# A change to a kernel

A Trainium2 kernel in raw Bass. Each change is traced through the code before it is run; then its result is given, and at the end why.

## The inputs

The reference program's inputs, by name, type and shape:

~~~text
x: float32 [16, 56, 128]
ctx_1024: float32 [16, 1500, 128]
mask_BxSxS2_if1: int32 [16, 56, 1500]
g_xattn: float32 [1]
g_ffn: float32 [1]
L0_xattn_qw: float32 [128, 128]
L0_xattn_qb: float32 [128]
L0_xattn_kw: float32 [128, 128]
L0_xattn_kb: float32 [128]
L0_xattn_vw: float32 [128, 128]
L0_xattn_vb: float32 [128]
L0_xattn_ow: float32 [128, 128]
L0_xattn_ob: float32 [128]
L0_ffn_gate_w: float32 [128, 8]
L0_ffn_bias: float32 [8]
L0_ffn_up_w: float32 [8, 128, 512]
L0_ffn_up_b: float32 [8, 512]
L0_ffn_down_w: float32 [8, 512, 128]
L0_ffn_down_b: float32 [8, 128]
L0_ffn_sw_up: float32 [128, 512]
L0_ffn_sb_up: float32 [512]
L0_ffn_sw_down: float32 [512, 128]
L0_ffn_sb_down: float32 [128]
~~~

## The kernel

This version passes the check below. Parts that the changes do not touch are left out, as marked.

~~~python
from contextlib import ExitStack
import numpy as np
import concourse.bass as bass
from concourse import mybir
ALU = mybir.AluOpType
ACT = mybir.ActivationFunctionType
F32 = mybir.dt.float32
F16 = mybir.dt.float16
I32 = mybir.dt.int32
AX = mybir.AxisListType
P = 128
B, S, D, H = 16, 56, 128, 16
DH = D // H
NK = 1500
KT = 12
KLAST = NK - (KT - 1) * P
PAIRS = H // 2
QW = 2 * S
HQ = H * S
RT = HQ // P
TOK = B * S
TT = TOK // P
MROW = 64
ONEROW = 96
QSPLIT = ONEROW - MROW
NR = S + 1
ROWS = MROW + NR
NCH = 3
CH = 512
VW = 2 * DH + 1
V_SCALE = 16.0
P_SCALE = 256.0
WIN = 4
H0 = [min(P * t // S, H - WIN) for t in range(RT)]
BIG = 32768.0
E = 8
NE = E + 1
HID = 4 * D
HC = HID // P
EPS = 1e-5
HALF = TOK // 2
def constants():
    row = np.arange(HQ).reshape(RT, P)
    head, query = row // S, row % S
    pick = (query[:, :, None] == np.arange(S)).transpose(1, 0, 2).astype(np.float32)
    own = (head[:, :, None] == (np.array(H0)[:, None] + np.arange(WIN))[:, None, :])
    own = np.repeat(own.transpose(1, 0, 2)[..., None], DH, axis=3).reshape(P, RT, WIN * DH)
    skip = np.insert(np.eye(S, dtype=np.float32), QSPLIT, 0.0, axis=0)
    onehot = np.tile(skip.astype(np.float16) * np.float16(BIG), (1, 2 * PAIRS))
    rank = np.tile(np.arange(E, 0, -1, dtype=np.float32), (P, TT))
# ... lines 51 to 58 left out
def flamingo_kernel(nc, d, out):
    with ExitStack() as ctx:
        def sb(name, shape, dt=F32):
            return ctx.enter_context(nc.sbuf_tensor(name, shape, dt))
        def sem(name):
            return ctx.enter_context(nc.semaphore(name))
# ... lines 65 to 84 left out
        q_hi = sb("q_hi", [64, 2, 4 * QW], F16)
        mask_raw = sb("mask_raw", [P, 2, NK], I32)
        mask_abs = sb("mask_abs", [P, 1])
        any_key = sb("any_key", [P, 1])
        fill = sb("fill", [P, 1])
        mask_add = sb("mask_add", [P, NK], F16)
        ctx_raw = sb("ctx_raw", [P, 2, KT, D])
        ctxT = sb("ctxT", [P, NK])
        k_hi = sb("k_hi", [P, NK], F16)
        k_lo = sb("k_lo", [P, NK], F16)
        keys = sb("keys", [P, 2, PAIRS, NK], F16)
        qrs = sb("qrs", [P, 2, PAIRS, 2, S], F16)
        ones_row = sb("ones_row", [1, NK], F16)
        q_stage = sb("q_stage", [P, PAIRS, 2, S], F16)
        v_ext = sb("v_ext", [P, 2, KT, H, VW], F16)
        pv_sum = sb("pv_sum", [P, RT * WIN, DH])
        p_hi = sb("p_hi", [P, 3, HQ], F16)
        p_lo = sb("p_lo", [P, 3, HQ], F16)
        p_scale = sb("p_scale", [P, 1])
        lo_row = sb("lo_row", [64, 1])
        max_part = sb("max_part", [QW, PAIRS, NCH])
        neg_max = sb("neg_max", [QW, PAIRS])
        probs = sb("probs", [P, 3, HQ])
        recip = sb("recip", [P, RT])
        normed = sb("normed", [P, RT, WIN * DH])
        blocks = sb("blocks", [P, RT, D])
        attnT = sb("attnT", [P, TOK])
        x_tok = sb("x_tok", [P, TT, D])
        o_bias = sb("o_bias", [P, D])
        gate_w = sb("gate_w", [P, E])
        gate_b = sb("gate_b", [P, E])
        up_b_raw = sb("up_b_raw", [NE * HC, P])
        up_bias = sb("up_bias", [P, NE * HC])
        down_b = sb("down_b", [NE, D])
        up_w = sb("up_w", [P, 2, HID])
        down_w = sb("down_w", [P, 2, HC, D])
        ln_stat = sb("ln_stat", [P, TT, 6])
        ln_mv = sb("ln_mv", [P, TT, 2])
        ln_rstd = sb("ln_rstd", [P, TT])
        xn = sb("xn", [P, TT, D])
        xnT = lnT[:, 0:TOK]
        score = sb("score", [P, TT, E])
        topv = sb("topv", [P, 2, TT])
        pick1 = sb("pick1", [P, TT, E])
        pick2 = sb("pick2", [P, TT, E])
        tmp = sb("tmp", [P, TT, E])
        tmpv = sb("tmpv", [P, TT])
        route = sb("route", [P, NE, TT])
        routeT = sb("routeT", [NE, TOK])
        acc = sb("acc", [P, TT, D])
        hidden = keys[:, :, :, :].rearrange("p u a k -> p (u a k)").bitcast(F32)[:, 0:2 * HC * TOK]\
            .rearrange("p (u c t) -> p u c t", u=2, c=HC)
        k_dram = nc.dram_tensor("k_dram", (2, P, NK), F16, kind="Internal").ap()
        ring = ctx.enter_context(nc.psum_tensor("ring", [P, 3, 512], F32))
        st = ctx.enter_context(nc.psum_tensor("st", [P, 2, 2, 512], F32))
        pv = ctx.enter_context(nc.psum_tensor("pv", [P, 512], F32))
        pv_win = pv[:, 0:RT * WIN * VW].rearrange("p (t h w) -> p t h w", t=RT, h=WIN)
        names = """
        consts_loaded weights_loaded x_loaded k_spilled ones_set
        w_turned w_copied stats_done rstd_var rstd_done ln_done ln_turned ln_copied q_made q_stored
        ctx_turned ctx_copied k_made k_hi_stored k_lo_stored v_made v_stored
        mask_abs_done any_done mask_ready onehot_placed q_blanked q_spread q_hi_done q_built blocks_zeroed v_hi_stored p_hi_done p_lo_done sums_read ones_placed
        q_moved scored max_read max_merged max_turned max_copied
        st_made exps_done pv_done recip_done normed_done blocks_done attn_made attn_stored dve_step
        ffn_consts gates_tanh projected x1_step x1_done ffn_var ffn_ln_done xn_turned xn_copied bias_turned
        bias_copied gate_made score_raw score_done route_step route_done route_turned route_copied
        bias_mixed acc_ready up_made hidden_done down_made mixed out_step out_ready out_stored
        """.split()
        s = {n: sem("s_" + n) for n in names}
        ctx_loaded = [sem(f"s_ctx_loaded{u}") for u in range(2)]
        mask_loaded = [sem(f"s_mask_loaded{u}") for u in range(2)]
        up_loaded = [sem(f"s_up_loaded{u}") for u in range(2)]
        down_loaded = [sem(f"s_down_loaded{u}") for u in range(2)]
        def turn(k, u):
            return k - u + 2
        keys_placed = [sem(f"s_keys_placed{c}") for c in range(NCH)]
        block = ctx.enter_context(nc.Block())
        mr = slice(MROW, ROWS)
        QA, QB = slice(MROW, ONEROW), slice(ONEROW + 1, ROWS)
        def known(k, below):
            return isinstance(k, int) and k < below
        def tile_keys(j):
            return P if j < KT - 1 else KLAST
        def chunk(c):
            return slice(c * CH, min((c + 1) * CH, NK))
        S_PER_STEP = [1, 2, 2, 2, 2, 2, 3, 3, 3, 2, 2, 0]
        STEPS, done = [], 0
        for j, count in enumerate(S_PER_STEP):
            STEPS.append({2: [("V", 0), ("V", 1), ("V", 2)], 3: [("T", 0), ("T", 1), ("T", 2)],
                          4: [("K", 0), ("K", 1), ("K", 2)], 5: [("A", 0)],
                          KT - 1: [("M", 0), ("M", 1), None]}.get(j, [])
                         + [("S", done + i) for i in range(count)])
            done += count
        Q_STEP = 7
        STEPS[Q_STEP][1:1] = [("Q", 0), ("Q", 1)]
        ORDER = [slot for step in STEPS for slot in step]
        assert done == PAIRS * NCH and len(ORDER) % 3 == 0
        RING = {slot: i % 3 for i, slot in enumerate(ORDER) if slot}
        KIND = {"V": (1, NCH, "v_stored"), "T": (2, NCH, "ctx_copied"), "K": (2, NCH, "k_lo_stored"),
                "Q": (2, 2, "q_built"), "A": (-1, 1, "attn_stored"), "S": (1, PAIRS * NCH, "max_read"),
                "M": (1, 2, "max_copied")}
        def present(slot, k):
            off = KIND[slot[0]][0]
            return not isinstance(k, int) or 0 <= k + off < B
        def ring_free(pe, k, slot):
            i = ORDER.index(slot)
            while True:
                i -= 3
                if i < 0:
                    i, k = i + len(ORDER), k - 1
                if known(k, -2):
                    return
                if ORDER[i] and present(ORDER[i], k):
                    off, count, name = KIND[ORDER[i][0]]
                    pe.wait_ge(s[name], count * (k + off) + ORDER[i][1] + 1)
                    return
        def sp_load_batch(sp, n):
            k, u = n
            src = d["ctx"][bass.ds(k, 1), :, :]
            sp.dma_start(ctx_raw[:, u, 0:KT - 1, :],
                         src[:, 0:(KT - 1) * P, :].rearrange("b (t p) d -> p (b t) d", p=P)).then_inc(ctx_loaded[u], 16)
            sp.dma_start(ctx_raw[0:KLAST, u, KT - 1, :],
                         src[:, (KT - 1) * P:NK, :].rearrange("b p d -> p (b d)")).then_inc(ctx_loaded[u], 16)
            msk = d["mask"][bass.ds(k, 1), :, :].rearrange("b q k -> q (b k)")
            sp.dma_start(mask_raw[QA, u, :], msk[0:QSPLIT, :]).then_inc(mask_loaded[u], 16)
            sp.dma_start(mask_raw[QB, u, :], msk[QSPLIT:S, :]).then_inc(mask_loaded[u], 16)
        def sp_place(sp, n, c):
            k, u = n
            if not known(k, 2):
                sp.wait_ge(s["st_made"], KT * (k - 2) + 4 * (c + 1))
            for rows in (QA, QB):
                nq = rows.stop - rows.start
                sp.dma_start(keys[rows, u, :, chunk(c)],
                             mask_add[rows, chunk(c)].unsqueeze(1).to_broadcast([nq, PAIRS, chunk(c).stop - c * CH]))\
                    .then_inc(keys_placed[c], 16)
            if c == 0:
                sp.wait_ge(s["k_spilled"], 32 * (k + 1))
            for r in range(4):
                sp.dma_start(keys[16 * r:16 * r + 16, u, :, chunk(c)],
                             k_dram[r % 2, :, chunk(c)].rearrange("(p i) k -> i p k", i=16))\
                    .then_inc(keys_placed[c], 16)
        def sp_unit(sp, b):
            k, u = b
            n = (k + 2, u)
            if not known(k, -2) and not (isinstance(k, int) and k + 2 >= B):
                sp.wait_ge(s["k_lo_stored"], NCH * (k + 3))
                sp.dma_start(k_dram[0], k_hi[:, :]).then_inc(s["k_spilled"], 16)
                sp.dma_start(k_dram[1], k_lo[:, :]).then_inc(s["k_spilled"], 16)
                if not (isinstance(k, int) and (k + 3 >= B or k + 3 < 2)):
                    sp_load_batch(sp, (k + 3, 1 - u))
                for c in range(NCH):
                    sp_place(sp, n, c)
        def pe_ctx_turn(pe, b, c):
            k, u = b
            ring_free(pe, k, ("T", c))
            if c == 0:
                pe.wait_ge(ctx_loaded[u], 16 * turn(k + 2, u))
            for i in range(4):
                j = 4 * c + i
                m = tile_keys(j)
                mm = nc.tensor.transpose(ring[:, RING[("T", c)], i * P:i * P + m],
                                         ctx_raw[0:m, u, j, :], ident[0:m, 0:m])
            mm.then_inc(s["ctx_turned"], 1)
        def pe_k(pe, b, c):
            k, u = b
            ring_free(pe, k, ("K", c))
            pe.wait_ge(s["ctx_copied"], NCH * (k + 2) + c + 1)
            w = chunk(c).stop - c * CH
            nc.tensor.matmul(ring[:, RING[("K", c)], 0:w], w_t[:, 1, :], ctxT[:, chunk(c)],
                             start=True, stop=True).then_inc(s["k_made"], 1)
        def pe_v(pe, b, c):
            k, u = b
            ring_free(pe, k, ("V", c))
            for i in range(4):
                j = 4 * c + i
                m = tile_keys(j)
                mm = nc.tensor.matmul(ring[0:m, RING[("V", c)], i * P:(i + 1) * P], ctxT[:, j * P:j * P + m],
                                      w_t[:, 2, :], start=True, stop=True)
            mm.then_inc(s["v_made"], 1)
        def pe_q_waits(pe, b):
            for g in range(2):
                ring_free(pe, b[0], ("Q", g))
            pe.wait_ge(s["q_blanked"], 2 * (b[0] + 3))
        def pe_q(pe, b, g):
            bank = ring[0:64, RING[("Q", g)], 0:4 * QW].rearrange("r (p h q) -> r p h q", p=4, h=2)
            for i in range(4):
                for h in range(2):
                    mm = nc.tensor.matmul(bank[:, i, h, :], q_any[mr, 4 * g + i, h, :, :].rearrange("q r d -> q (r d)"),
                                          skip[mr, :], start=True, stop=True)
            mm.then_inc(s["q_spread"], 1)
        def pe_score(pe, b, m):
            k, u = b
            c, p = divmod(m, PAIRS)
            w = chunk(c).stop - c * CH
            ring_free(pe, k, ("S", m))
            if m == 0:
                pe.wait_ge(s["q_moved"], k + 2)
            if p == 0:
                pe.wait_ge(keys_placed[c], 96 * (k + 2))
            nc.tensor.matmul(ring[0:QW, RING[("S", m)], 0:w],
                             qrs[0:ROWS, 1 - u, p, :, :].rearrange("r h q -> r (h q)"),
                             keys[0:ROWS, 1 - u, p, chunk(c)], start=True, stop=True).then_inc(s["scored"], 1)
        def pe_max_row(pe, b, g):
            k, u = b
            ring_free(pe, k, ("M", g))
            if g == 0:
                pe.wait_ge(s["max_merged"], k + 2)
            for i in range(4):
                mm = nc.tensor.matmul(ring[ONEROW:ONEROW + 1, RING[("M", g)], i * QW:(i + 1) * QW],
                                      neg_max[:, 4 * g + i:4 * g + i + 1], ident[0:QW, 0:QW], start=True, stop=True)
            mm.then_inc(s["max_turned"], 1)
        def pe_scores_t(pe, b, j):
            k, u = b
            m = tile_keys(j)
            if j == 0:
                pe.wait_ge(s["max_copied"], 2 * (k + 1))
            if j >= 2 or not known(k, 1):
                pe.wait_ge(s["p_hi_done"], KT * k + j - 1)
            for p in range(PAIRS):
                mm = nc.tensor.matmul(st[0:m, j % 2, p // 4, QW * (p % 4):QW * (p % 4 + 1)],
                                      keys[0:ROWS, u, p, j * P:j * P + m],
                                      qrs[0:ROWS, u, p, :, :].rearrange("r h q -> r (h q)"),
                                      start=True, stop=True)
            mm.then_inc(s["st_made"], 1)
        def pe_pv(pe, b, j):
            k, u = b
            m = tile_keys(j)
            pe.wait_ge(s["p_lo_done"], KT * k + j + 1)
            if j == 0:
                pe.wait_ge(s["v_stored"], NCH * (k + 1))
                if not known(k, 1):
                    pe.wait_ge(s["sums_read"], k)
            for t in range(RT):
                for part in (p_hi, p_lo):
                    mm = nc.tensor.matmul(pv_win[:, t, :, :].rearrange("p h w -> p (h w)"),
                                          part[0:m, j % 3, t * P:(t + 1) * P],
                                          v_ext[0:m, u, j, H0[t]:H0[t] + WIN, :].rearrange("p h w -> p (h w)"),
                                          start=(j == 0 and t == 0 and part is p_hi),
                                          stop=(j == KT - 1 and part is p_lo), skip_group_check=True)
            mm.then_inc(s["pv_done"], 1)
        def pe_attn(pe, b):
            k, u = b
            if known(-k if isinstance(k, int) else k, -B + 1):
                pe.wait_ge(s["attn_stored"], B - 1)
            else:
                ring_free(pe, k, ("A", 0))
            pe.wait_ge(s["blocks_done"], k)
            for t in range(RT):
                mm = nc.tensor.matmul(ring[:, RING[("A", 0)], 0:S], blocks[:, t, :], pick[:, t, :],
                                      start=(t == 0), stop=(t == RT - 1))
            mm.then_inc(s["attn_made"], 1)
        PE_SLOT = {"T": pe_ctx_turn, "K": pe_k, "V": pe_v, "S": pe_score, "M": pe_max_row,
                   "Q": pe_q, "A": lambda pe, b, c: pe_attn(pe, b)}
        def attends(k):
            return not isinstance(k, int) or k >= 0
        LAG = 2
        def pe_unit(pe, b):
            k, u = b
            for j in range(KT):
                if j == Q_STEP and present(("Q", 0), k):
                    pe_q_waits(pe, b)
                for slot in STEPS[j]:
                    if slot and slot[0] != "M" and present(slot, k):
                        PE_SLOT[slot[0]](pe, b, slot[1])
                if attends(k):
                    pe_scores_t(pe, b, j)
                if j >= LAG and attends(k):
                    pe_pv(pe, b, j - LAG)
                if j < LAG and attends(k - 1) and not known(k, 1):
                    pe_pv(pe, (k - 1, 1 - u), KT - LAG + j)
            for g in range(2):
                if present(("M", g), k):
                    pe_max_row(pe, b, g)
        def act_ctx(act, b, c):
            k, u = b
            act.wait_ge(s["ctx_turned"], NCH * (k + 2) + c + 1)
            if c == 0 and not known(k, -1):
                act.wait_ge(s["v_made"], NCH * (k + 2))
            w = chunk(c).stop - c * CH
            nc.scalar.activation(ctxT[:, chunk(c)], ring[:, RING[("T", c)], 0:w],
                                 ACT.Copy).then_inc(s["ctx_copied"], 1)
        def act_k_hi(act, b, c):
            k, u = b
            act.wait_ge(s["k_made"], NCH * (k + 2) + c + 1)
            if c == 0 and not known(k, -1):
                for x in keys_placed:
                    act.wait_ge(x, 96 * (k + 2))
            w = chunk(c).stop - c * CH
            nc.scalar.activation(k_hi[:, chunk(c)], ring[:, RING[("K", c)], 0:w], ACT.Identity,
                                 bias=k_bias[:, 0:1]).then_inc(s["k_hi_stored"], 1)
        def v_parts(b, c):
            v = 1 - b[1]
            src = ring[:, RING[("V", c)], :].rearrange("p (n w) -> p n w", w=DH)
            full = 4 if c < NCH - 1 else 3
            dst = v_ext[:, v, 4 * c:4 * c + full, :, :].rearrange("p i h w -> p (i h) w")
            out_ = [(src[:, 0:full * H, :], dst)]
            if c == NCH - 1:
                out_.append((src[0:KLAST, 3 * H:4 * H, :], v_ext[0:KLAST, v, KT - 1, :, :]))
            return out_
        def act_v(act, b, c):
            k, u = b
            act.wait_ge(s["v_made"], NCH * (k + 1) + c + 1)
            if c == 0 and not known(k, 1):
                act.wait_ge(s["pv_done"], KT * k)
            for src, dst in v_parts(b, c):
                op = nc.scalar.activation(dst[:, :, 0:DH], src, ACT.Copy, scale=V_SCALE)
            op.then_inc(s["v_hi_stored"], 1)
        def act_query(act, b):
            k, u = b
            act.wait_ge(s["any_done"], 2 * (k + 3))
            if not known(k, -1):
                act.wait_ge(s["q_spread"], 2 * (k + 2))
            for h in range(2):
                nc.scalar.activation(q_any[mr, :, h, :, h * DH:(h + 1) * DH],
                                     q_all[mr, bass.ds(k + 2, 1), :].rearrange("q b (p d) -> q (b p) d", p=PAIRS)
                                     [:, :, h * DH:(h + 1) * DH].unsqueeze(2).to_broadcast([NR, PAIRS, 4, DH]),
                                     ACT.Copy, scale=any_key[mr, 0:1]).then_inc(s["q_blanked"], 1)
        def act_q_hi(act, b, g):
            k, u = b
            act.wait_ge(s["q_spread"], 2 * (k + 2) + g + 1)
            if not known(k, -1):
                act.wait_ge(s["q_built"], 2 * (k + 1) + g + 1)
            nc.scalar.activation(q_hi[:, g, :], ring[0:64, RING[("Q", g)], 0:4 * QW], ACT.Copy,
                                 scale=lo_row[:, 0:1]).then_inc(s["q_hi_done"], 1)
        def act_attn(act, b):
            k, u = b
            act.wait_ge(s["attn_made"], k)
            nc.scalar.activation(attnT[:, bass.ds((k - 1) * S, S)], ring[:, RING[("A", 0)], 0:S], ACT.Identity,
                                 bias=v_bias[:, 0:1]).then_inc(s["attn_stored"], 1)
        def act_max_row(act, b, g):
            k, u = b
            act.wait_ge(s["max_turned"], 2 * (k + 1) + g + 1)
            nc.scalar.activation(qrs[ONEROW:ONEROW + 1, 1 - u, 4 * g:4 * g + 4, :, :].rearrange("r p h q -> r (p h q)"),
                                 ring[ONEROW:ONEROW + 1, RING[("M", g)], 0:4 * QW],
                                 ACT.Copy).then_inc(s["max_copied"], 1)
        def act_exp(act, b, j):
            k, u = b
            m = tile_keys(j)
            act.wait_ge(s["st_made"], KT * k + j + 1)
            if j >= 3 or not known(k, 1):
                act.wait_ge(s["pv_done"], KT * k + j - 2)
            for dst, what in ((probs, "exps_done"), (p_hi, "p_hi_done")):
                nc.scalar.activation(dst[0:m, j % 3, :].rearrange("p (h c) -> p h c", h=2),
                                     st[0:m, j % 2, :, 0:HQ // 2], ACT.Exp, bias=p_scale[0:m, 0:1])\
                    .then_inc(s[what], 1)
        ACT_SLOT = {"T": act_ctx, "K": act_k_hi, "V": act_v,
                    "Q": act_q_hi, "A": lambda act, b, c: act_attn(act, b)}
        def act_unit(act, b):
            k, u = b
            for j in range(KT):
                if j == Q_STEP - 1 and present(("Q", 0), k):
                    act_query(act, b)
                for slot in STEPS[j]:
                    if slot and slot[0] in ACT_SLOT and present(slot, k):
                        ACT_SLOT[slot[0]](act, b, slot[1])
                if attends(k):
                    act_exp(act, b, j)
            for g in range(2):
                if present(("M", g), k):
                    act_max_row(act, b, g)
        def dve_mask(dve, b):
            k, u = b
            dve.wait_ge(mask_loaded[u], 16 * turn(k + 2, u))
            nc.vector.tensor_reduce(mask_abs[mr, :], mask_raw[mr, u, :], AX.X, ALU.max,
                                    apply_absolute_value=True).then_inc(s["mask_abs_done"], 1)
            dve.wait_ge(s["mask_abs_done"], k + 3)
            if not known(k, -1):
                dve.wait_ge(s["q_blanked"], 2 * (k + 2))
                dve.wait_ge(s["onehot_placed"], k + 2)
            nc.vector.tensor_scalar(any_key[mr, :], mask_abs[mr, :], 0.0, None,
                                    ALU.is_gt).then_inc(s["any_done"], 1)
            dve.wait_ge(s["any_done"], 2 * (k + 2) + 1)
            nc.vector.tensor_scalar(fill[mr, :], any_key[mr, :], -BIG, None, ALU.mult).then_inc(s["any_done"], 1)
            dve.wait_ge(s["any_done"], 2 * (k + 2) + 2)
            if not known(k, -1):
                for x in keys_placed:
                    dve.wait_ge(x, 96 * (k + 2))
            nc.vector.tensor_scalar(mask_add[mr, :], mask_raw[mr, u, :], 0.0, fill[mr, 0:1],
                                    ALU.is_equal, ALU.mult).then_inc(s["mask_ready"], 1)
        def dve_k_lo(dve, b, c):
            k, u = b
            dve.wait_ge(s["k_hi_stored"], NCH * (k + 2) + c + 1)
            w = chunk(c).stop - c * CH
            nc.vector.scalar_tensor_tensor(out=k_lo[:, chunk(c)], in0=ring[:, RING[("K", c)], 0:w],
                                           scalar=k_bias[:, 0:1], in1=k_hi[:, chunk(c)],
                                           op0=ALU.add, op1=ALU.subtract).then_inc(s["k_lo_stored"], 1)
        def dve_v_lo(dve, b, c):
            k, u = b
            dve.wait_ge(s["v_hi_stored"], NCH * (k + 1) + c + 1)
            for src, dst in v_parts(b, c):
                op = nc.vector.scalar_tensor_tensor(out=dst[:, :, DH:2 * DH], in0=src, scalar=V_SCALE,
                                                    in1=dst[:, :, 0:DH], op0=ALU.mult, op1=ALU.subtract)
            op.then_inc(s["v_stored"], 1)
        def dve_q(dve, b, g):
            k, u = b
            dve.wait_ge(s["q_hi_done"], 2 * (k + 2) + g + 1)
            if g == 0 and not known(k, -1):
                dve.wait_ge(s["q_moved"], k + 2)
            nc.vector.tensor_tensor(q_stage[0:64, 4 * g:4 * g + 4, :, :].rearrange("r p h q -> r (p h q)"),
                                    ring[0:64, RING[("Q", g)], 0:4 * QW], q_hi[:, g, :],
                                    ALU.subtract).then_inc(s["q_built"], 1)
        def dve_move_q(dve, b):
            k, u = b
            dve.wait_ge(s["q_built"], 2 * (k + 2))
            dve.wait_ge(s["onehot_placed"], k + 2)
            if not known(k, 1):
                dve.wait_ge(s["st_made"], KT * k)
            nc.vector.tensor_copy(qrs[0:ROWS, 1 - u, :, :, :].rearrange("r p h q -> r (p h q)"),
                                  q_stage[0:ROWS, :, :, :].rearrange("r p h q -> r (p h q)"))\
                .then_inc(s["q_moved"], 1)
        def dve_max(dve, b, m):
            k, u = b
            c, p = divmod(m, PAIRS)
            w = chunk(c).stop - c * CH
            dve.wait_ge(s["scored"], PAIRS * NCH * (k + 1) + m + 1)
            nc.vector.tensor_reduce(max_part[:, p, c:c + 1], ring[0:QW, RING[("S", m)], 0:w], AX.X,
                                    ALU.max).then_inc(s["max_read"], 1)
        def dve_merge_max(dve, b):
            k, u = b
            dve.wait_ge(s["max_read"], PAIRS * NCH * (k + 2))
            if not known(k, 0):
                dve.wait_ge(s["max_turned"], 2 * (k + 1))
            nc.vector.tensor_reduce(neg_max[:, :], max_part[:, :, :], AX.X, ALU.max,
                                    negate=True).then_inc(s["max_merged"], 1)
        def dve_norm(dve, b):
            k, u = b
            dve.wait_ge(s["pv_done"], KT * k)
            nc.vector.reciprocal(recip[:, :], pv_win[:, :, WIN - 1, VW - 1:VW]).then_inc(s["recip_done"], 1)
            nc.vector.tensor_reduce(pv_sum[:, :, :].rearrange("p n w -> p (n w)"),
                                    pv_win[:, :, :, 0:2 * DH].rearrange("p t h (v w) -> p (t h) w v", v=2),
                                    AX.X, ALU.add).then_inc(s["sums_read"], 1)
            dve.wait_ge(s["recip_done"], k)
            dve.wait_ge(s["sums_read"], k)
            if not known(k, 2):
                dve.wait_ge(s["blocks_done"], k - 1)
            nc.vector.tensor_tensor(normed[:, :, :].rearrange("p t (h w) -> p t h w", h=WIN),
                                    pv_sum[:, :, :].rearrange("p (t h) w -> p t h w", t=RT),
                                    recip[:, :].unsqueeze(2).unsqueeze(3).to_broadcast([P, RT, WIN, DH]),
                                    ALU.mult).then_inc(s["normed_done"], 1)
        DVE_SLOT = {"K": dve_k_lo, "S": dve_max, "V": dve_v_lo, "Q": dve_q}
        def dve_unit(dve, b):
            k, u = b
            if present(("V", 0), k):
                dve_move_q(dve, b)
            for j in range(KT):
                if j == 2 and present(("A", 0), k):
                    dve_norm(dve, b)
                if j == 3 and present(("K", 0), k):
                    dve_mask(dve, b)
                for slot in STEPS[j]:
                    if slot and slot[0] in DVE_SLOT and present(slot, k):
                        DVE_SLOT[slot[0]](dve, b, slot[1])
            if present(("S", 0), k):
                dve_merge_max(dve, b)
        def pool_blocks(pool, b):
            k, u = b
            pool.wait_ge(s["normed_done"], k)
            if not known(k, 2):
                pool.wait_ge(s["attn_made"], k - 1)
            for t in range(RT):
                op = nc.gpsimd.tensor_tensor(blocks[:, t, DH * H0[t]:DH * (H0[t] + WIN)], normed[:, t, :],
                                             own[:, t, :], ALU.mult)
            op.then_inc(s["blocks_done"], 1)
        def pool_onehot(pool, b):
            k, u = b
            pool.wait_ge(s["any_done"], 2 * (k + 3))
            if not known(k, -1):
                pool.wait_ge(s["q_moved"], k + 2)
            if attends(k):
                pool.wait_ge(s["p_lo_done"], KT * k + Q_STEP)
            nc.gpsimd.tensor_tensor(q_stage[mr, :, :, :].rearrange("r p h q -> r (p h q)"), onehot[mr, :],
                                    any_key[mr, 0:1].to_broadcast([NR, PAIRS * QW]),
                                    ALU.mult).then_inc(s["onehot_placed"], 1)
        def pool_p_lo(pool, b, j):
            k, u = b
            m = tile_keys(j)
            if j == Q_STEP and present(("Q", 0), k):
                pool.wait_ge(s["onehot_placed"], k + 3)
            pool.wait_ge(s["p_hi_done"], KT * k + j + 1)
            nc.gpsimd.tensor_tensor(p_lo[0:m, j % 3, :], probs[0:m, j % 3, :], p_hi[0:m, j % 3, :],
                                    ALU.subtract).then_inc(s["p_lo_done"], 1)
        def pool_unit(pool, b):
            k, u = b
            for j in range(KT):
                if j == Q_STEP and present(("Q", 0), k):
                    pool_onehot(pool, b)
                if attends(k):
                    pool_p_lo(pool, b, j)
                if j == 3 and present(("A", 0), k):
                    pool_blocks(pool, b)
        def units(eng, unit):
            for k in (-2, -1, 0):
                unit(eng, (k, k % 2))
            with eng.Fori(1, B - 4, 2) as i:
                for v in range(2):
                    unit(eng, (eng.snap(i + v), 1 - v))
            for k in (B - 3, B - 2, B - 1):
                unit(eng, (k, k % 2))
        down_banks = [[ring[:, 0, :], ring[:, 1, :]], [ring[:, 2, :], pv[:, :]]]
        TILES = [range(0, 4), range(4, TT)]
        def sp_expert(sp, e, v):
            if e >= 2:
                sp.wait_ge(s["up_made"], HC * (e - 1))
            sp.dma_start(up_w[:, v, :], d["up_w"][bass.ds(e, 1), :, :].rearrange("e k i -> k (e i)"))\
                .then_inc(up_loaded[v], 16)
            if e >= 2:
                sp.wait_ge(s["down_made"], 2 * (e - 1))
            sp.dma_start(down_w[:, v, :, :],
                         d["down_w"][bass.ds(e, 1), :, :].rearrange("e (c i) h -> i (e c) h", c=HC))\
                .then_inc(down_loaded[v], 16)
        def pe_up(pe, e, v):
            pe.wait_ge(up_loaded[v], 8 * turn(e, v))
            for c in range(HC):
                if not isinstance(e, int) or 4 * e + c >= 2:
                    pe.wait_ge(s["hidden_done"], HC * e + c - 1)
                for h in range(2):
                    mm = nc.tensor.matmul(st[:, c % 2, h, 0:HALF], up_w[:, v, c * P:(c + 1) * P],
                                          xnT[:, h * HALF:(h + 1) * HALF], start=True, stop=True)
                mm.then_inc(s["up_made"], 1)
        def act_gelu(act, e, v):
            for c in range(HC):
                act.wait_ge(s["up_made"], HC * e + c + 1)
                if c == 0 and (not isinstance(e, int) or e >= 2):
                    act.wait_ge(s["down_made"], 2 * (e - 1))
                nc.scalar.activation(hidden[:, v, c, :].rearrange("p (h t) -> p h t", h=2),
                                     st[:, c % 2, :, 0:HALF], ACT.Gelu,
                                     bias=up_bias[:, bass.ds(e * HC + c, 1)]).then_inc(s["hidden_done"], 1)
        def pe_down(pe, e, v):
            pe.wait_ge(down_loaded[v], 8 * turn(e, v))
            pe.wait_ge(s["hidden_done"], HC * (e + 1))
            for h in range(2):
                if not isinstance(e, int) or e >= 2:
                    pe.wait_ge(s["mixed"], 2 * (e - 2) + h + 1)
                for i, t in enumerate(TILES[h]):
                    for c in range(HC):
                        mm = nc.tensor.matmul(down_banks[v][h][:, i * P:(i + 1) * P],
                                              hidden[:, v, c, t * P:(t + 1) * P], down_w[:, v, c, :],
                                              start=(c == 0), stop=(c == HC - 1))
                mm.then_inc(s["down_made"], 1)
        def dve_mix(dve, e, v):
            for h in range(2):
                dve.wait_ge(s["down_made"], 2 * e + h + 1)
                if not isinstance(e, int) or e >= 1:
                    dve.wait_ge(s["mixed"], 2 * (e - 1) + h + 1)
                for i, t in enumerate(TILES[h]):
                    op = nc.vector.scalar_tensor_tensor(out=acc[:, t, :], in0=down_banks[v][h][:, i * P:(i + 1) * P],
                                                        scalar=route[:, bass.ds(e, 1), t:t + 1]
                                                        .rearrange("p e t -> p (e t)"),
                                                        in1=acc[:, t, :], op0=ALU.mult, op1=ALU.add)
                op.then_inc(s["mixed"], 1)
        @block.sync
        def _(sp):
            sp.dma_start(xq[QA, :, :], d["x"][:, 0:QSPLIT, :].rearrange("b q d -> q b d")).then_inc(s["x_loaded"], 16)
            sp.dma_start(xq[QB, :, :], d["x"][:, QSPLIT:S, :].rearrange("b q d -> q b d")).then_inc(s["x_loaded"], 16)
            for i, w in enumerate(("qw", "kw", "vw", "ow")):
                sp.dma_start(w_raw[:, i, :], d[w]).then_inc(s["weights_loaded"], 16)
            sp.dma_start(ident[:, :], d["c_ident"]).then_inc(s["weights_loaded"], 16)
# ... lines 642 to 674 left out
        NFFN = 9
        NCONST = 6
# ... lines 677 to 718 left out
        def _(pe):
# ... lines 720 to 731 left out
            for g in range(4):
                pe.wait_ge(s["ln_copied"], 1 + g // 2)
                for i in range(4):
                    b = 4 * g + i
                    mm = nc.tensor.matmul(st[mr, g // 2, g % 2, i * D:(i + 1) * D],
                                          lnT[:, b * NR:(b + 1) * NR], w_t[:, 0, :], start=True, stop=True)
                mm.then_inc(s["q_made"], 1)
            pe.wait_ge(s["ones_placed"], 16)
            units(pe, pe_unit)
            for j in range(KT - LAG, KT):
                pe_pv(pe, (B - 1, 1), j)
            pe_attn(pe, (B, 0))
            pe.wait_ge(s["attn_stored"], B)
            for h in range(2):
                for i, t in enumerate(TILES[h]):
                    mm = nc.tensor.matmul(down_banks[0][h][:, i * P:(i + 1) * P], attnT[:, t * P:(t + 1) * P],
                                          w_t[:, 3, :], start=True, stop=True)
                mm.then_inc(s["projected"], 1)
            for h in range(2):
                for i, t in enumerate(TILES[h]):
                    pe.wait_ge(s["ffn_var"], 2 * TT + 2 + t + 1)
                    if h == 1:
# ... lines 754 to 769 left out
            for h in range(2):
                for i, t in enumerate(TILES[h]):
                    mm = nc.tensor.transpose(down_banks[0][h][0:NE, i * P:(i + 1) * P], route[:, :, t], ident[:, :])
                mm.then_inc(s["route_turned"], 1)
            for h in range(2):
                pe.wait_ge(s["route_copied"], h + 1)
                for i, t in enumerate(TILES[h]):
                    mm = nc.tensor.matmul(down_banks[1][h][:, i * P:(i + 1) * P], routeT[:, t * P:(t + 1) * P],
                                          down_b[:, :], start=True, stop=True)
# ... lines 779 to 790 left out
        def _(dve):
            nc.vector.memset(xq[ONEROW:ONEROW + 1, :, :], 0.0).then_inc(s["dve_step"], 1)
            nc.vector.memset(p_scale[:, :], float(np.log(P_SCALE))).then_inc(s["ones_set"], 1)
            nc.vector.memset(lo_row[0:32, :], 0.0).then_inc(s["ones_set"], 1)
            nc.vector.memset(lo_row[32:64, :], 1.0).then_inc(s["ones_set"], 1)
# ... lines 796 to 802 left out
            for b in range(B):
                dve.wait_ge(s["stats_done"], B if b == 0 else B + b)
                nc.vector.bn_aggr(mv[mr, b, :], stat[mr, b, :]).then_inc(s["stats_done"], 1)
            dve.wait_ge(s["stats_done"], 2 * B)
            nc.vector.tensor_scalar(rstd[mr, :], mv[mr, :, 1:2].rearrange("p b o -> p (b o)"), EPS, None,
                                    ALU.add).then_inc(s["stats_done"], 1)
            dve.wait_ge(s["rstd_var"], 1)
# ... lines 810 to 815 left out
            for g in range(4):
                dve.wait_ge(s["q_made"], g + 1)
                nc.vector.tensor_tensor(q_all[mr, 4 * g:4 * g + 4, :],
                                        st[mr, g // 2, g % 2, :].rearrange("q (b d) -> q b d", b=4),
                                        q_bias[mr, :].unsqueeze(1).to_broadcast([NR, 4, D]), ALU.add)\
                    .then_inc(s["dve_step"], 1)
            dve.wait_ge(s["dve_step"], 6)
            nc.vector.tensor_scalar(q_all[mr, :, :], q_all[mr, :, :], float(DH) ** -0.5, None,
                                    ALU.mult).then_inc(s["q_stored"], 1)
            units(dve, dve_unit)
# ... lines 826 to 847 left out
            dve.wait_ge(s["ffn_var"], 2 * TT)
            nc.vector.tensor_scalar(ln_rstd[:, :], ln_mv[:, :, 1:2].rearrange("p t o -> p (t o)"), EPS, None,
                                    ALU.add).then_inc(s["ffn_var"], 1)
            dve.wait_ge(s["ffn_ln_done"], 1)
# ... lines 852 to 862 left out
            def then(op):
                op.then_inc(s["route_step"], 1)
                steps[0] += 1
                dve.wait_ge(s["route_step"], steps[0])
            def over_experts(v):
                return v.unsqueeze(2).to_broadcast([P, TT, E])
            rank3 = rank[:, :].rearrange("p (t e) -> p t e", e=E)
            then(nc.vector.memset(route[:, E, :], 1.0))
            for r, chosen in enumerate((pick1, pick2)):
                then(nc.vector.tensor_reduce(topv[:, r, :], score[:, :, :], AX.X, ALU.max))
                then(nc.vector.tensor_tensor(tmp[:, :, :], score[:, :, :], over_experts(topv[:, r, :]), ALU.is_equal))
# ... lines 874 to 881 left out
            then(nc.vector.reciprocal(tmpv[:, :], tmpv[:, :]))
            for r, chosen in enumerate((pick1, pick2)):
                then(nc.vector.tensor_tensor(topv[:, r, :], topv[:, r, :], tmpv[:, :], ALU.mult))
                then(nc.vector.tensor_tensor(chosen[:, :, :], chosen[:, :, :], over_experts(topv[:, r, :]), ALU.mult))
# ... lines 886 to 917 left out
        def _(pool):
            nc.gpsimd.memset(mask_raw[ONEROW:ONEROW + 1, :, :], 1).then_inc(s["blocks_zeroed"], 1)
            pool.wait_ge(s["blocks_zeroed"], 1)
            nc.gpsimd.memset(q_any[mr, :, :, :, :], 0.0).then_inc(s["blocks_zeroed"], 1)
            pool.wait_ge(s["blocks_zeroed"], 2)
            nc.gpsimd.memset(blocks[:, :, :], 0.0).then_inc(s["blocks_zeroed"], 1)
            pool.wait_ge(s["blocks_zeroed"], 3)
            pool.wait_ge(s["consts_loaded"], 16 * NCONST)
            pool.wait_ge(s["q_stored"], 1)
            units(pool, pool_unit)
            pool_blocks(pool, (B, 0))
_INS = {
# ... lines 930 to 934 left out
def kernel(**inputs):
# ... lines 936 to 938 left out
    for k, routed, shared in (("up_w", "L0_ffn_up_w", "L0_ffn_sw_up"), ("up_b", "L0_ffn_up_b", "L0_ffn_sb_up"),
                              ("down_w", "L0_ffn_down_w", "L0_ffn_sw_down"),
                              ("down_b", "L0_ffn_down_b", "L0_ffn_sb_down")):
        arrays[k] = np.concatenate([np.asarray(inputs[routed]), np.asarray(inputs[shared])[None]])
    arrays.update(constants())
    nc = _bacc.Bacc("TRN2", target_bir_lowering=False, num_devices=1)
    feeds, aps = {}, {}
    for k, a in arrays.items():
        feeds["in_" + k] = a
        aps[k] = nc.dram_tensor("in_" + k, a.shape, mybir.dt.from_np(a.dtype), kind="ExternalInput").ap()
    out = nc.dram_tensor("out_0", (B, S, D), F32, kind="ExternalOutput").ap()
# ... lines 950 to 953 left out
~~~

## The check

Each version is built for the chip and then run in the instruction-level simulator with its race detector on. The run must end, and the outputs must be finite and agree with the reference within bounds. A version can fail by a data race, a semaphore race, a deadlock, NaN or inf, wrong values, a read of memory that it has not written, or a refusal by the build. The simulator fills memory that was never written with NaN and refuses most reads of bytes that still belong to an earlier tile. The race detector takes semaphore waits and drains, with what follows from them, as order. Queue order serves between TensorE's matmuls and transposes, except in the row-tile case below; on another engine it does not order a compute instruction's write after an earlier compute instruction's read, whatever the distance. It also counts as data races, when nothing orders them, two engines on one PSUM bank and 32-partition quadrant, reads included; two matmuls from different row tiles of one tiling mode into one bank and quadrant; and two Pool instructions in which different Q7 cores both read or both write the same 16 partitions, the cores being counted from each operand's start partition. A wait on an engine's compute instruction covers its earlier compute instructions. Most reads of SBUF or PSUM bytes last written under another tensor's name are refused, padding included.

## Change 1, to the kernel above

~~~diff
--- before.py
+++ after.py
@@ -167,16 +167,14 @@
             return P if j < KT - 1 else KLAST
         def chunk(c):
             return slice(c * CH, min((c + 1) * CH, NK))
-        S_PER_STEP = [1, 2, 2, 2, 2, 2, 3, 3, 3, 2, 2, 0]
         STEPS, done = [], 0
-        for j, count in enumerate(S_PER_STEP):
-            STEPS.append({2: [("V", 0), ("V", 1), ("V", 2)], 3: [("T", 0), ("T", 1), ("T", 2)],
-                          4: [("K", 0), ("K", 1), ("K", 2)], 5: [("A", 0)],
-                          KT - 1: [("M", 0), ("M", 1), None]}.get(j, [])
-                         + [("S", done + i) for i in range(count)])
+        for others, count in (("V0", 2), ("V1 T0", 1), ("V2 T1", 1), ("K0 T2", 2), ("K1", 2), ("K2", 2),
+                              ("A0", 3), ("Q0 Q1", 2), ("", 3), ("", 3), ("", 3), ("M0 M1 -", 0)):
+            scores = [("S", done + i) for i in range(count)]
+            others = [None if x == "-" else (x[0], int(x[1])) for x in others.split()]
+            STEPS.append(scores[:1] + others + scores[1:])
             done += count
-        Q_STEP = 7
-        STEPS[Q_STEP][1:1] = [("Q", 0), ("Q", 1)]
+        Q_STEP = STEPS.index(next(step for step in STEPS if ("Q", 0) in step))
         ORDER = [slot for step in STEPS for slot in step]
         assert done == PAIRS * NCH and len(ORDER) % 3 == 0
         RING = {slot: i % 3 for i, slot in enumerate(ORDER) if slot}
@@ -341,13 +339,13 @@
         def pe_unit(pe, b):
             k, u = b
             for j in range(KT):
+                if attends(k):
+                    pe_scores_t(pe, b, j)
                 if j == Q_STEP and present(("Q", 0), k):
                     pe_q_waits(pe, b)
                 for slot in STEPS[j]:
                     if slot and slot[0] != "M" and present(slot, k):
                         PE_SLOT[slot[0]](pe, b, slot[1])
-                if attends(k):
-                    pe_scores_t(pe, b, j)
                 if j >= LAG and attends(k):
                     pe_pv(pe, b, j - LAG)
                 if j < LAG and attends(k - 1) and not known(k, 1):
@@ -423,10 +421,14 @@
             act.wait_ge(s["st_made"], KT * k + j + 1)
             if j >= 3 or not known(k, 1):
                 act.wait_ge(s["pv_done"], KT * k + j - 2)
-            for dst, what in ((probs, "exps_done"), (p_hi, "p_hi_done")):
-                nc.scalar.activation(dst[0:m, j % 3, :].rearrange("p (h c) -> p h c", h=2),
-                                     st[0:m, j % 2, :, 0:HQ // 2], ACT.Exp, bias=p_scale[0:m, 0:1])\
-                    .then_inc(s[what], 1)
+            nc.scalar.activation(probs[0:m, j % 3, :].rearrange("p (h c) -> p h c", h=2),
+                                 st[0:m, j % 2, :, 0:HQ // 2], ACT.Exp, bias=p_scale[0:m, 0:1])\
+                .then_inc(s["exps_done"], 1)
+        def act_exp_hi(act, b, j):
+            m = tile_keys(j)
+            nc.scalar.activation(p_hi[0:m, j % 3, :].rearrange("p (h c) -> p h c", h=2),
+                                 st[0:m, j % 2, :, 0:HQ // 2], ACT.Exp, bias=p_scale[0:m, 0:1])\
+                .then_inc(s["p_hi_done"], 1)
         ACT_SLOT = {"T": act_ctx, "K": act_k_hi, "V": act_v,
                     "Q": act_q_hi, "A": lambda act, b, c: act_attn(act, b)}
         def act_unit(act, b):
@@ -434,11 +436,13 @@
             for j in range(KT):
                 if j == Q_STEP - 1 and present(("Q", 0), k):
                     act_query(act, b)
+                if attends(k):
+                    act_exp(act, b, j)
                 for slot in STEPS[j]:
                     if slot and slot[0] in ACT_SLOT and present(slot, k):
                         ACT_SLOT[slot[0]](act, b, slot[1])
                 if attends(k):
-                    act_exp(act, b, j)
+                    act_exp_hi(act, b, j)
             for g in range(2):
                 if present(("M", g), k):
                     act_max_row(act, b, g)
~~~

### Trace

1. The hunks, in order.
- Schedule table: `S_PER_STEP` and the dict give way to a literal list. V moves from step 2 to steps 0, 1, 2; T from 3 to 1, 2, 3; K from 4 to 3, 4, 5; A from 5 to 6. Q stays at step 7. `ORDER` and `RING` (banks of `ring`) follow.
- `pe_unit`: `pe_scores_t` (bank `st`, `st_made`, waits on `p_hi_done`) goes before the slots of a step.
- `act_exp` is split. It keeps the waits and the write of `probs`; `act_exp_hi` writes `p_hi` and increments `p_hi_done`, with no wait of its own.
- `act_unit`: `act_exp`, then the slots, then `act_exp_hi`.

2. Table by hand.
- Step 0 is S0 V0 S1; step 1 is S2 V1 T0; step 2 is S3 V2 T1; step 3 is S4 K0 T2 S5; step 4 is S6 K1 S7; step 5 is S8 K2 S9.
- Step 6 is S10 A0 S11 S12; step 7 is S13 Q0 Q1 S14; steps 8 to 10 hold S15 to S23; step 11 is M0 M1 None.
- S counts are 2+1+1+2+2+2+3+2+3+3+3 = 24 = PAIRS*NCH. The length is 39, divisible by 3, so the assert holds. `Q_STEP` comes out as 7, as before.
- Bank 1 holds, in order, V0 (index 1), V1 (4), V2 (7), K0 (10). Bank 2 holds S1, T0 (5), T1 (8), T2 (11).

3. `act_exp_hi` has no wait. Is `st` complete and `p_hi` free when it runs? On the same queue `act_exp` has already waited for `st_made` at `KT * k + j + 1` and for `pv_done` at `KT * k + j - 2`. The latter covers the earlier readers of slot `j % 3` of both `probs` and `p_hi`, since `pe_pv` waited for `p_lo_done`. `st` is rewritten for tile j+2 only after `p_hi_done` reaches KT*k+j+1, and that increment comes after both reads. Operands are unchanged. This closes.

4. T0 now comes before V2. Does `act_ctx` block something that V2 needs? `act.wait_ge(s["v_made"], NCH * (k + 2))` asks for V2 of the same unit, which the PE issues in step 2.
- Before V2 the PE issues scores_t(2), which wants `p_hi_done` >= KT*k+1. `act_exp_hi` of j = 0 gives that in ACT step 0.
- S3 follows S2 in bank 0 and needs a DVE read that does not depend on T0.
- V2 follows V1 in bank 1 and needs `v_stored`, reached through `act_v` of V1, which sits before T0 in ACT step 1.
- T1 comes after V2, and its bank needs T0 copied.

Taken alone, this ordering closes. It does assume that V0 and V1 can be copied.

5. V0 is now in step 0. What does `act_v` wait for there? For c = 0 and k >= 1: `act.wait_ge(s["pv_done"], KT * k)`. That means every `pe_pv` of unit k-1, tiles 10 and 11 included. The PE issues those two late, inside unit k: `if j < LAG and attends(k - 1) and not known(k, 1): pe_pv(pe, (k - 1, 1 - u), KT - LAG + j)`, after the slots of steps 0 and 1.

6. First trips. In unit -2 V is absent, since k+1 = -1. Units -1 and 0 have V, but `not known(k, 1)` is false, so `act_v` does not wait for `pv_done`.
- In unit -1, V1 waits for `v_stored` >= 1, and ACT and DVE supply it. T0 waits for `v_made` >= 3, and step 2 supplies it.
- In unit 0, scores_t(0) waits for `max_copied` >= 2, which comes from the M slots of unit -1. exp(3) waits for `pv_done` >= 1, and the PE issues that `pe_pv` at the end of step 2.
- Step 2 of unit 0 runs pv(0), and so on up to pv(9) in step 11. `pv_done` leaves unit 0 at 10.

Nothing stops these units.

7. Unit 1, the first trip of the Fori, where k is a snapped value, so `known` is false.
- PE step 0: scores_t(0), S0, V0, S1, then pv(0, 10). `pv_done` becomes 11.
- ACT step 0: exp(0) waits for `pv_done` >= 12 + 0 - 2 = 10, which is met. Then `act_v` of V0 waits for `pv_done` >= 12 and stands.
- PE step 1: scores_t(1) wants `p_hi_done` >= 12, met by unit 0. S2 is in bank 0 after S0; the DVE reads S0 before it reaches V0, so S2 issues. Then V1.
- `ring_free` for V1: the index is 4, and 4 - 3 = 1 is V0, present. `KIND["V"]` gives (1, 3, "v_stored"), so the PE waits for `v_stored` >= 3*(1+1)+0+1 = 7.

8. Who can bring `v_stored` to 7? Only `dve_v_lo` of V0 in unit 1, after `dve.wait_ge(s["v_hi_stored"], NCH * (k + 1) + c + 1)`, that is `v_hi_stored` >= 7. That increment belongs to `act_v` of V0, which stands at `pv_done` >= 12 with the count at 11. The twelfth increment is pv(0, 11), behind V1 and T0 in the PE's step 1.

The PE's stream cannot pass its own wait: the reordering that the Trainium skill grants TensorE pulls LDWEIGHTS ahead, while its matmuls stay in program order. The cycle is PE V1, DVE V0, ACT V0, PE pv(0, 11). No other line increments `pv_done`, `v_hi_stored` or `v_stored` in what is printed. The finding is a hang in unit 1.

9. Could another path avoid it? In the kernel before the change V0 sat in step 2, after both late `pe_pv` calls, so the wait for `KT * k` was met by then. Now V1 precedes the second one. The condition depends on program order and counts alone, not on timing.

10. Could something else be met earlier, in units -2 to 0?
- K0 in step 3 waits for `ctx_copied` of chunk 0, copied in step 1.
- `pe_v` reads `ctxT` completed by the previous unit: `pe_k` waited for the last copy, and the rewrite waits for `v_made`.
- A0 in step 6 follows K2 in bank 2 and waits for `k_lo_stored`. `pool_blocks` at j == 3 still precedes it.
- Q0 and Q1 follow S11 and S12, both read by the DVE in step 6.
- In unit -2 the slots of K, T and Q alone use `ring`; `ring_free` skips absent slots back to a present one.

No race shows up there, and no refusal of operands either, as every operand keeps its form.

11. The hang in unit 1 is certain on every schedule and is the first fault met. The printed lines carry the whole cycle, so the parts left out do not bear on it. The forecast is a deadlock.

Verdict before the run: it deadlocks (chance of passing: 3 in 100).

### Result

The version deadlocked.

~~~text
DeadlockException: Deadlock detected!
simulate(): machine quiescent with 25 timeline(s) still parked — deadlock:
  Core 0: PE waits for DVE, DVE waits for ACT, ACT waits for PE.
  The program has branches, so an instruction said to be still to come may never run.
  Core 0: PE is stuck at I-1851 (Matmult, kernel.py:259): s_v_stored (Sem121) is 6 and must be >= 7. DVE I-4611 (TensorScalarPtr, kernel.py:479) would add 1, but DVE is stuck at it; 11 more instructions would add to it.
  Core 0: 
~~~

## Why change 1 failed

Another version passed the same check. Against the failing version:

~~~diff
--- before.py
+++ after.py
@@ -356,8 +356,8 @@
         def act_ctx(act, b, c):
             k, u = b
             act.wait_ge(s["ctx_turned"], NCH * (k + 2) + c + 1)
-            if c == 0 and not known(k, -1):
-                act.wait_ge(s["v_made"], NCH * (k + 2))
+            if not known(k, -1):
+                act.wait_ge(s["v_made"], NCH * (k + 1) + c + 1)
             w = chunk(c).stop - c * CH
             nc.scalar.activation(ctxT[:, chunk(c)], ring[:, RING[("T", c)], 0:w],
                                  ACT.Copy).then_inc(s["ctx_copied"], 1)
@@ -382,8 +382,8 @@
         def act_v(act, b, c):
             k, u = b
             act.wait_ge(s["v_made"], NCH * (k + 1) + c + 1)
-            if c == 0 and not known(k, 1):
-                act.wait_ge(s["pv_done"], KT * k)
+            if not known(k, 1):
+                act.wait_ge(s["pv_done"], KT * (k - 1) + 4 * (c + 1))
             for src, dst in v_parts(b, c):
                 op = nc.scalar.activation(dst[:, :, 0:DH], src, ACT.Copy, scale=V_SCALE)
             op.then_inc(s["v_hi_stored"], 1)
~~~

The rule that decides the case is in the code: a wait that stands ahead of the instruction bringing its count, around a loop of engines, is never met. The change moved V0 into step 0 and V1 into step 1. In `act_v`, chunk 0 waits `pv_done` at `KT * k`, that is, for all twelve `pe_pv` of unit k-1, but the PE issues tiles 10 and 11 of those after the slots of steps 0 and 1 of unit k.

In unit 1 the count leaves unit 0 at 10, and tile 10 makes it 11. V1's `ring_free` needs `v_stored` 3*2+0+1 = 7, while units -1 and 0 gave 6, the message's figures. `dve_v_lo` of V0 waits for `act_v`, which stands at 11 of 12, and the twelfth `pe_pv` is behind V1. Formerly V sat in step 2, after both late calls.

The repair's `KT * (k - 1) + 4 * (c + 1)` asks 4, 8 and 12 in unit 1. That is a cure: chunk c overwrites only tiles 4c to 4c+3 of `v_ext`, and the count covers their readers. Chunk 2's 12 is met because V2 is in step 2.

A chip would hang too (not run): the Trainium skill's TensorE page keeps matmuls in program order, and its PSUM page makes the ScalarE and VectorE queues strict FIFO.

The trace in hindsight. The forecast was right. Steps 5, 7 and 8 decided it: the wait for `KT * k` at V0, `pv_done` at 11 against 12, and V1 in front of the twelfth `pe_pv`. The message gives the same counts (6, needing 7) and the same three engines. Tested against the code: the index list of step 2, the first trips in step 6, the unit 1 counts in step 7, the old placement in step 9. Step 4's finding that T0's wait on V2 alone makes no cycle still holds by the code; no run isolates it. Step 10's finding of no race is not settled for A0, which a run that stopped here did not reach.

To carry over. When a slot is moved earlier in a software-pipelined schedule, recount each wait that asks for the previous unit's total, and check that the increments still owed come from instructions ahead of the moved slot and of whatever waits on it in the issuing engine's order.
